# A change to a kernel

A Trainium2 kernel in raw Bass. Each change is traced through the code before it is run; then its result is given, and at the end why.

## The inputs

From the reference program:

~~~python
kernel_name = 'mk_flamingo_gated_d2_seqx_r4_1506d0'
~~~

The reference program's inputs, by name, type and shape:

~~~text
x: float32 [8, 256, 1024]
ctx_4096: float32 [8, 256, 1024]
g_xattn: float32 [2]
g_ffn: float32 [2]
L0_ffn_gate_w: float32 [16, 1024]
L0_ffn_u: float32 [1792, 1024]
L0_ffn_g: float32 [1792, 1024]
L0_ffn_d: float32 [1024, 1792]
L1_xattn_Wq: float32 [1024, 1024]
L1_xattn_bq: float32 [1024]
L1_xattn_Wk: float32 [1024, 1024]
L1_xattn_bk: float32 [1024]
L1_ffn_w_gate: float32 [512, 1024]
L1_ffn_s_wgate: float32 [512]
L1_ffn_w_up: float32 [512, 1024]
L1_ffn_s_wup: float32 [512]
L1_ffn_w_down: float32 [1024, 512]
L1_ffn_s_wdown: float32 [1024]
L1_ffn_inv_gate: float32 [1024]
L1_ffn_inv_up: float32 [1024]
L1_ffn_inv_inter: float32 [512]
~~~

## The kernel

This version passes the check below. Parts that the changes do not touch are left out, as marked.

~~~python
from contextlib import ExitStack, contextmanager
import numpy as np
import concourse.bass as bass
from concourse import mybir
from concourse.alu_op_type import AluOpType as ALU
F32 = mybir.dt.float32
F32R = mybir.dt.float32r
BF16 = mybir.dt.bfloat16
I32 = mybir.dt.int32
U32 = mybir.dt.uint32
ACT = mybir.ActivationFunctionType
AX_X = mybir.AxisListType.X
P = 128
B, L, D = 8, 256, 1024
# ... lines 15 to 36 left out
def at_least(eng, sem, n):
    if not isinstance(n, int) or n > 0:
        eng.wait_ge(sem, n)
# ... lines 40 to 78 left out
def lag_attention(nc, x, ctx, gate, tables, Wq, Wq_home, X, scales_after, produced):
    C = 512
    with ExitStack() as ctx_:
        def sb(name, shape, dt=F32):
            return ctx_.enter_context(nc.sbuf_tensor("la_" + name, shape, dt))
# ... lines 84 to 86 left out
        bank = [ctx_.enter_context(nc.psum_tensor(f"la_bank{i}", [P, 512], F32)) for i in range(8)]
# ... lines 88 to 107 left out
        tg = sb("tg", [P, 1])
# ... lines 109 to 131 left out
        norm = BatchScale(nc, ctx_, "first_ln")
        norm.signal_with(sem)
# ... lines 134 to 158 left out
        def _(sp):
            def load_x(b):
                at_least(sp, x_in, 16 * b)
                sp.dma_start(X[:, bass.ds(2 * b, 2), :], x[bass.ds(b, 1)].rearrange("o (j p) d -> p (o j) d", p=P)).then_inc(x_in, 16)
# ... lines 163 to 169 left out
            sp.dma_start(graw[:], column(gate, 0)).then_inc(s["gate_in"], 16)
# ... lines 171 to 174 left out
            def fill(tile):
                sp.dma_start(produced[bass.ds(tile * P, P), :], zeros[:]).then_inc(s["filled"], 16)
# ... lines 177 to 192 left out
        def _(pool):
            pool.memset(ident[:], 1.0).then_inc(s["pchain"], 1)
            pool.wait_ge(s["pchain"], 1)
            pool.affine_select(out=ident[:], in_=ident[:], compare_op=ALU.is_equal, fill=0.0, base=0,
                               pattern=[[-1, P]], channel_multiplier=1).then_inc(s["consts"], 1)
            pool.memset(no_first[:], 1.0).then_inc(s["pchain"], 1)
            pool.wait_ge(s["pchain"], 2)
            pool.memset(no_first[0:1, :], 0.0).then_inc(s["consts"], 1)
            scales_after.prepare(pool)
            norm.prepare(pool)
            def v_halves(u, b, h):
                pool.wait_ge(v_in[h], 16 * (b + 1))
                pool.tensor_tensor(v_less[:, h, :], v_raw[:, h, 0, :], v_raw[:, h, 1, :], ALU.subtract).then_inc(s["v_fold"], 1)
                pool.tensor_tensor(v_raw[:, h, 0, :], v_raw[:, h, 0, :], v_raw[:, h, 1, :], ALU.add).then_inc(s["v_fold"], 1)
            def q_halves(u):
                pool.wait_ge(s["q_ready"], 2 * u + 2)
                pool.tensor_tensor(q_less[:], q_n[:, 0, :], q_n[:, 1, :], ALU.subtract).then_inc(s["q_fold"], 1)
                pool.tensor_tensor(q_n[:, 0, :], q_n[:, 0, :], q_n[:, 1, :], ALU.add).then_inc(s["q_fold"], 1)
            def w_halves(u, g):
# ... lines 212 to 216 left out
                pool.tensor_tensor(a, a, b, ALU.add).then_inc(s["w_fold"], 1)
            def c_sums(u):
                at_least(pool, s["prods"], 4 * u + 2)
                at_least(pool, s["corr_pe"], 2 * u)
                pool.tensor_tensor(cs[:, 0, :], prod[:, 0, :], prod[:, 1, :], ALU.add).then_inc(s["sums"], 1)
                at_least(pool, s["prods"], 4 * u + 4)
                pool.tensor_tensor(cs[:, 1, :], prod[:, 2, :], prod[:, 3, :], ALU.subtract).then_inc(s["sums"], 1)
            def o_sum(u, i):
# ... lines 225 to 227 left out
                pool.tensor_tensor(osum[:, i, :], oprod[:, a, :], oprod[:, a + 1, :],
                                   ALU.add if i % 2 == 0 else ALU.subtract).then_inc(s["osums"], 1)
# ... lines 230 to 254 left out
        def _(act):
            act.wait_ge(s["gate_in"], 16)
            act.activation(tg[:], graw[:], ACT.Tanh).then_inc(s["tgd"], 1)
            act.wait_ge(s["consts"], 2)
            def normalise(u, b, h, j):
                at_least(act, s["spec_q"], u)
                tile = 2 * b + j
                xs = X[:, bass.ds(tile, 1), halfsl(h)]
                act.wait_ge(norm.ready, b + 1)
                scale, bias = norm.scale[:, bass.ds(tile, 1)], norm.shift[:, bass.ds(tile, 1)]
                act.activation(q_n[:, j, :], xs, ACT.Identity, scale=scale, bias=bias).then_inc(s["q_ready"], 1)
# ... lines 266 to 288 left out
            def exponent(u, c):
                at_least(act, s["maxed"], 4 * u + c + 1)
                at_least(act, s["wtr"], u)
                act.activation(wt[:, c, :], corr[:, c, :], ACT.Exp, bias=neg_max[:, c:c + 1]).then_inc(s["exed"], 1)
            def share(u, c):
                act.wait_ge(s["wrec"], 4 * u + c + 1)
                act.activation(wt[:, c, :], wt[:, c, :], ACT.Identity, scale=wrec[:, c:c + 1]).then_inc(s["wdone"], 1)
# ... lines 296 to 326 left out
        def _(dve):
# ... lines 328 to 335 left out
            def c_products(u, h):
# ... lines 337 to 339 left out
                for i, (qk, vk) in enumerate(((0, 0), (1, 2), (1, 1), (0, 2))):
                    dve.tensor_tensor(prod[:, i, :], bank[qk][:], v_spectrum(u, vk), ALU.mult).then_inc(s["prods"], 1)
            def top_lags(u, earlier, between):
                def finish(c, part):
# ... lines 344 to 350 left out
                    else:
                        dve.reciprocal(wrec[:, c:c + 1], wsum[:, c:c + 1]).then_inc(s["wrec"], 1)
                for c in range(4):
# ... lines 354 to 361 left out
                    dve.tensor_scalar(neg_max[:, c:c + 1], top[:, c, 0:1], -1.0, None, ALU.mult).then_inc(s["maxed"], 1)
# ... lines 363 to 382 left out
            def o_products(u, h):
# ... lines 384 to 386 left out
                for i, two in enumerate(pairs):
                    at_least(dve, s["osums"], 4 * u + (i - 1 if i >= 2 else 0))
                    for k, (vk, bk) in enumerate(two):
                        dve.tensor_tensor(oprod[:, 2 * (i % 2) + k, :], bank[bk][:], v_spectrum(u, vk),
                                          ALU.mult).then_inc(s["oprods"], 1)
            def add(u, b, h, j):
                at_least(dve, s["out_pe"], 2 * u + j + 1)
                xs = X[:, bass.ds(2 * b + j, 1), halfsl(h)]
                dve.scalar_tensor_tensor(out=xs, in0=bank[4 + j][:].rearrange("p (a c) -> p a c", a=1), scalar=tg[:, 0:1], in1=xs,
                                         op0=ALU.mult, op1=ALU.add).then_inc(s[f"added{j}"], 1)
# ... lines 397 to 429 left out
        def _(pe):
            pe.wait_ge(s["tab_in"], 16)
            pe.wait_ge(s["consts"], 1)
# ... lines 433 to 511 left out
class BatchScale:
    LINKS = 2
    STEPS = 8
    def __init__(self, nc, ctx, tag):
        def sb(name, shape):
            return ctx.enter_context(nc.sbuf_tensor(f"{tag}_{name}", shape, F32))
# ... lines 518 to 522 left out
        self.scale, self.shift = (sb(n, [P, TILES]) for n in ("scale", "shift"))
    def signal_with(self, sem):
        self.chain, self.var_ready, self.set, self.links, self.taken, self.ready = (
            sem(f"{self.tag}_{n}") for n in ("chain", "var_ready", "set", "links", "taken", "ready"))
    def prepare(self, pool):
        for column, value in ((self.power, -0.5), (self.eps, EPS), (self.less, -1.0), (self.half, -0.5), (self.more, 1.5), (self.one, 1.0)):
            pool.memset(column, value).then_inc(self.set, 1)
        pool.memset(self.other, 0.0).then_inc(self.taken, 1)
    def on_pool(self, pool, b, n=None):
        n = b if n is None else n
        if isinstance(n, int) and n == 0:
            pool.wait_ge(self.set, 6)
        pool.wait_ge(self.var_ready, n + 1)
        mean, variance = self.mv[:, :, 0], self.mv[:, :, 1]
        def link(i, out, one, two, op):
            pool.tensor_tensor(out, one, two, op).then_inc(self.links, 1)
            pool.wait_ge(self.links, self.STEPS * n + i)
        link(1, self.var, variance, self.eps, ALU.add)
        link(2, self.root, self.var, self.power, ALU.pow)
        link(3, self.step, self.root, self.root, ALU.mult)
        link(4, self.step, self.step, self.var, ALU.mult)
        link(5, self.step, self.step, self.half, ALU.mult)
        link(6, self.step, self.step, self.more, ALU.add)
        link(7, self.now, self.root, self.step, ALU.mult)
        link(8, self.var, mean, self.less, ALU.mult)
        pool.tensor_tensor(self.other, self.half, self.half, ALU.mult).then_inc(self.taken, 1)
        pool.tensor_tensor(self.scale[:, bass.ds(2 * b, 2)], self.now, self.one, ALU.mult)
        pool.tensor_tensor(self.shift[:, bass.ds(2 * b, 2)], self.var, self.now, ALU.mult).then_inc(self.ready, 1)
        pool.wait_ge(self.ready, n + 1)
    def variance(self, dve, X, b, n=None):
        n = b if n is None else n
        dve.memset(self.spare, 0.0)
        for j in range(2):
            for g in range(2):
                x = X[:, bass.ds(2 * b + j, 1), g * 512:(g + 1) * 512].rearrange("p o d -> p (o d)")
                last = dve.bn_stats(self.stats[:, j, g, :], x)
        last.then_inc(self.chain, 1)
        dve.wait_ge(self.chain, n + 1)
        dve.wait_ge(self.taken, n + 1)
        dve.memset(self.spare, 0.0)
        for j in range(2):
            last = dve.bn_aggr(self.mv[:, j, :], self.stats[:, j, :, :].rearrange("p a b -> p (a b)"))
        last.then_inc(self.var_ready, 1)
# ... lines 566 to 568 left out
def merged_part(buffer, n):
    return buffer[:, n // 2, (n % 2) * 512:(n % 2 + 1) * 512]
# ... lines 571 to 575 left out
def route(nc, gate_wT, X, norm, normal, listed, slots, weights, first_tile, Wk, W, M32, bk, bq,
          shift, key_bias, constant):
    with ExitStack() as ctx:
        def sb(name, shape, dt=F32):
            return ctx.enter_context(nc.sbuf_tensor("rt_" + name, shape, dt))
# ... lines 581 to 583 left out
        RING = 4
        bank = [ctx.enter_context(nc.psum_tensor(f"rt_bank{i}", [P, 512], F32)) for i in range(8)]
        xn = sb("xn", [P, RING, D])
# ... lines 587 to 590 left out
        before = sb("before", [P, P])
# ... lines 592 to 615 left out
        by_bias = sb("by_bias", [P, 2, D])
        key_sum = sb("key_sum", [P, KD])
        names = "gw_in consts turned xnT_act xnT_dve logits one xn_ready chain sums_pe slots_ready ex_ready gap_ready hot list_pe b_in wk_in dot by_bias columns key_sum key_hi m_pe m_out".split()
        s = {n: sem(n) for n in names}
        stored = [sem(f"stored{i}") for i in range(RING)]
        norm.signal_with(sem)
        block = ctx.enter_context(nc.Block())
        @block.sync
        def _(sp):
# ... lines 625 to 630 left out
            for t in range(TILES):
                sp.wait_ge(s["xn_ready"], t + 1)
                sp.dma_start(normal[t * P:(t + 1) * P, :], xn[:, t % RING, :]).then_inc(stored[t % RING], 16)
                if t % 2 == 1 and t // 2 + 1 < KD:
                    load_part(t // 2 + 1)
            for i in range(RING):
                sp.wait_ge(stored[i], 16 * (TILES // RING))
        @block.gpsimd
        def _(pool):
            pool.memset(ones[:], 1.0).then_inc(s["one"], 1)
            pool.wait_ge(s["one"], 1)
            pool.affine_select(out=ident[:], in_=ones[:], compare_op=ALU.is_equal, fill=0.0, base=0,
                               pattern=[[-1, P]], channel_multiplier=1).then_inc(s["consts"], 1)
            pool.affine_select(out=before[:], in_=ones[:], compare_op=ALU.is_gt, fill=0.0, base=0,
                               pattern=[[1, P]], channel_multiplier=-1).then_inc(s["consts"], 1)
            pool.iota(expert_i[:], pattern=[[1, EXPERTS]], base=0, channel_multiplier=0,
                      allow_small_or_imprecise_dtypes=True).then_inc(s["consts"], 1)
            pool.iota(token[:], pattern=[[P, TILES]], base=0, channel_multiplier=1,
                      allow_small_or_imprecise_dtypes=True).then_inc(s["consts"], 1)
            pool.iota(count_i[:], pattern=[[1, P]], base=0, channel_multiplier=0,
                      allow_small_or_imprecise_dtypes=True).then_inc(s["consts"], 1)
            norm.prepare(pool)
            norm.on_pool(pool, B - 1, 0)
        @block.scalar
        def _(act):
            def normalise(t):
                if t >= RING:
                    act.wait_ge(s["turned"], t - RING + 1)
                    act.wait_ge(stored[t % RING], 16 * (t // RING))
                if t == TILES - 2:
                    act.wait_ge(norm.ready, 1)
                act.activation(xn[:, t % RING, :], X[:, t, :], ACT.Identity, scale=norm.scale[:, t:t + 1],
                               bias=norm.shift[:, t:t + 1]).then_inc(s["xn_ready"], 1)
# ... lines 664 to 682 left out
        def _(dve):
            norm.variance(dve, X, B - 1, 0)
            dve.memset(key_bias[:, :, 3].bitcast(F32), 0.0)
            dve.wait_ge(s["b_in"], 32)
            dve.tensor_tensor(bb[:], b_raw[:, 0, :], b_raw[:, 1, :], ALU.mult).then_inc(s["dot"], 1)
            dve.wait_ge(s["dot"], 1)
            dve.tensor_reduce(b_sum[:], bb[:], AX_X, ALU.add).then_inc(s["dot"], 1)
            def weigh(v, k):
                w, factor, total = W[v][:, k, :], b_raw[:, v, k:k + 1], by_bias[:, v, :]
                if k == 0:
                    made = dve.tensor_scalar(total, w, factor, None, ALU.mult)
                else:
                    dve.wait_ge(s["by_bias"], KD * v + k)
                    made = dve.scalar_tensor_tensor(out=total, in0=w, scalar=factor, in1=total, op0=ALU.mult, op1=ALU.add)
# ... lines 697 to 705 left out
            def link(ins):
                nonlocal n
                n += 1
                ins.then_inc(s["chain"], 1)
                dve.wait_ge(s["chain"], n)
# ... lines 711 to 720 left out
            dve.wait_ge(s["consts"], 3)
# ... lines 722 to 726 left out
            dve.tensor_tensor(both[:], is_k[0][:], is_k[1][:], ALU.add).then_inc(s["chain"], 1)
            n += 1
            dve.wait_ge(s["ex_ready"], 1)
            link(dve.tensor_scalar(weights[:, :, 0], gap[:], 1.0, None, ALU.add))
            link(dve.reciprocal(weights[:, :, 0], weights[:, :, 0]))
            link(dve.tensor_tensor(weights[:, :, 1], gap[:], weights[:, :, 0], ALU.mult))
# ... lines 733 to 736 left out
            for t in range(TILES):
                link(dve.tensor_tensor(earlier[:, t + 1, :], earlier[:, t, :], column_sum[:, t, :], ALU.add))
            link(dve.tensor_scalar(tiles[:], earlier[:, TILES, :], (P - 1) / 2, 1.0 / P, ALU.add, ALU.mult))
            link(dve.tensor_scalar(tiles[:], tiles[:], MAGIC, MAGIC, ALU.add, ALU.subtract))
            link(dve.tensor_scalar(tiles[:], tiles[:], 1.0, None, ALU.max))
            link(dve.memset(tiles_at[:, 0:1], 0.0))
            for e in range(EXPERTS):
                link(dve.tensor_tensor(tiles_at[:, e + 1:e + 2], tiles_at[:, e:e + 1], tiles[:, e:e + 1], ALU.add))
            dve.tensor_copy(first_tile[:], tiles_at[:])
            link(dve.tensor_tensor(rank[:], rank[:], earlier[:, 0:TILES, :], ALU.add))
            link(dve.scalar_tensor_tensor(out=rank[:], in0=tiles_at[:, 0:EXPERTS].unsqueeze(1).broadcast_to([P, TILES, EXPERTS]),
                                          scalar=float(P), in1=rank[:], op0=ALU.mult, op1=ALU.add))
            for k in range(2):
                link(dve.tensor_tensor(is_k[k][:], is_k[k][:], rank[:], ALU.mult))
                link(dve.tensor_reduce(slot_f[:, :, k], is_k[k][:], AX_X, ALU.add))
# ... lines 752 to 756 left out
            dve.wait_ge(s["consts"], 5)
# ... lines 758 to 761 left out
            dve.tensor_tensor(by_token, by_token, token[:].unsqueeze(2).broadcast_to([P, TILES, 2 * ROW_TILES]), ALU.mult).then_inc(s["hot"], 1)
            for i in range(RING):
                dve.wait_ge(stored[i], 16 * (TILES // RING))
# ... lines 765 to 780 left out
        def _(pe):
            pe.wait_ge(s["consts"], 3)
# ... lines 783 to 786 left out
            def sums():
                pe.wait_ge(s["chain"], 6)
# ... lines 789 to 833 left out
def experts(nc, gate_up, down, normal, listed, produced, first_tile, W, M32, M, features_T, fT, fT_parts):
    with ExitStack() as ctx:
        held = ctx.enter_context(phase_semaphores(nc))
        def sb(name, shape, dt=F32):
            return ctx.enter_context(nc.sbuf_tensor("ex_" + name, shape, dt))
        def sem(name):
            return held("ex_" + name)
        bank = [ctx.enter_context(nc.psum_tensor(f"ex_bank{i}", [P, 512], F32)) for i in range(8)]
# ... lines 842 to 844 left out
        dn = sb("dn", [INTER, SLOTS, D])
        small = sb("small", [P, 4], I32)
        current, nought, spare = small[:, 0:2], small[:, 2:3], small[:, 3:4]
        xr = sb("xr", [P, 2, D])
# ... lines 849 to 851 left out
        y, xs = W[1][:, 0, :], W[1][:, 1, :]
        ident = sb("ident", [P, P])
        names = """one consts current rows_ready rows_held turned xT_act xT_dve gate_done up_half up_done silu_done hT_ready down_done
# ... lines 855 to 867 left out
        def _(sp):
# ... lines 869 to 877 left out
            for e in range(EXPERTS):
                lo, hi = bounds(sp, e)
                with sp.Fori(lo, hi) as g:
                    row = sp.snap(g * P)
                    sp.wait_ge(s["y_dve"], g + 2)
                    sp.dma_start(produced[bass.ds(row, P), :], y[:]).then_inc(s["y_st"], 16)
# ... lines 884 to 887 left out
        def _(pool):
            pool.memset(ident[:], 1.0).then_inc(s["one"], 1)
            pool.wait_ge(s["one"], 1)
            pool.affine_select(out=ident[:], in_=ident[:], compare_op=ALU.is_equal, fill=0.0, base=0,
                               pattern=[[-1, P]], channel_multiplier=1).then_inc(s["consts"], 1)
            made = [0]
            def gather(g, half):
                made[0] += 2
                if isinstance(g, int):
# ... lines 897 to 899 left out
                pool.tensor_tensor(current[:, half:half + 1], listed[:, bass.ds(g, 1)], nought[:], ALU.add).then_inc(s["current"], 1)
                pool.wait_ge(s["current"], reached)
                pool.tensor_tensor(spare[:], nought[:], nought[:], ALU.add).then_inc(s["current"], 1)
                pool.indirect_dma_start(out=xr[:, half, :], out_offset=None, in_=normal,
                                        in_offset=bass.IndirectOffsetOnAxis(ap=current[:, half:half + 1], axis=0)).then_inc(arrived[half], 16)
# ... lines 905 to 923 left out
        def _(act):
# ... lines 925 to 934 left out
            def tile(g):
# ... lines 936 to 938 left out
                if isinstance(g, int) and g < KD:
                    part = merged_columns(g)
                    act.activation(M[0][part], M32[part], ACT.Copy).then_inc(s["m_hi"], 1)
                elif isinstance(g, int):
# ... lines 943 to 956 left out
        def _(dve):
# ... lines 958 to 962 left out
            def hold(g):
                dve.wait_ge(s["rows_ready"], g + 1)
                at_least(dve, s["turned"], 2 * g)
                dve.tensor_copy(xs, xr[:, bass.ds(g % 2, 1), :].rearrange("p o d -> p (o d)")).then_inc(s["rows_held"], 1)
# ... lines 967 to 971 left out
            def tile(g):
                dve.wait_ge(s["silu_done"], g + 1)
                dve.wait_ge(s["up_done"], g + 1)
                dve.tensor_tensor(hT[:], sg[:], bank[1][0:INTER, 0:P], ALU.mult).then_inc(s["hT_ready"], 1)
                rows_out(g + 1)
                hold(g + 2)
                if isinstance(g, int) and g < KD:
# ... lines 979 to 981 left out
                elif isinstance(g, int):
# ... lines 983 to 993 left out
        def _(pe):
            pe.wait_ge(s["consts"], 1)
            def turn(g):
                pe.wait_ge(s["rows_held"], g + 1)
                for k in range(KD):
                    m = pe.transpose(bank[2 + k // 4][:, (k % 4) * P:(k % 4 + 1) * P], xs[:, k * P:(k + 1) * P], ident[:])
# ... lines 1000 to 1028 left out
SCORE_SCALE = float(D) ** -0.5
def context_attention(nc, produced, slots, weights, ffn_gate, features, features_T, M, shift, key_bias, constant, gate, X,
                      after, ffn, xn, xT, fT, fT_parts):
    with ExitStack() as ctx:
        def sb(name, shape, dt=F32):
            return ctx.enter_context(nc.sbuf_tensor("xa_" + name, shape, dt))
# ... lines 1035 to 1039 left out
        bank = [ctx.enter_context(nc.psum_tensor(f"xa_bank{i}", [P, 512], F32)) for i in range(8)]
        norm = BatchScale(nc, ctx, "ln")
        norm.signal_with(sem)
        after.signal_with(sem)
        got = ffn.rows
        gates = sb("gates", [P, 3])
        tg_ffn, tg, half_constant = gates[:, 0:1], gates[:, 1:2], gates[0:2, 2:3]
# ... lines 1047 to 1051 left out
        f = sb("f", [P, 2, D])
# ... lines 1053 to 1058 left out
        row_max, bias, row_sum, row_gain = (small[:, i, :] for i in range(4))
        names = """gate_in consts one tg_done xn_ready turned xT_act xT_dve g_pe g_out s_pe maxed exped p_turned pT_out
                   out_pe added nought at combined row_gate row_pe row_hi row_lo ones fT_in fT_hi fT_lo f_in chain gains""".split()
# ... lines 1062 to 1071 left out
        def _(sp):
            sp.dma_start(tg, column(gate, 1)).then_inc(s["gate_in"], 16)
            sp.dma_start(tg_ffn, column(ffn_gate, 0)).then_inc(s["gate_in"], 16)
# ... lines 1075 to 1082 left out
            for b in range(1, B):
                if b + 1 < B:
                    load_turned(b + 1)
                load_rows(b)
            sp.wait_ge(s["combined"], 4 * B)
            for i in range(2):
                sp.dma_start(got[i][:], ffn.smooth_rows[i]).then_inc(ffn.rows_in[i], 16)
        @block.gpsimd
        def _(pool):
            pool.memset(nought, 0).then_inc(s["nought"], 1)
            pool.wait_ge(s["nought"], 1)
            def gather(b, i):
# ... lines 1095 to 1098 left out
                pool.tensor_tensor(place, slots[:].rearrange("p t k -> p (t k)")[:, bass.ds(n, 1)], nought, ALU.add).then_inc(s["at"], 1)
                pool.wait_ge(s["at"], 2 * n + 1)
                pool.tensor_tensor(spare, nought, nought, ALU.add).then_inc(s["at"], 1)
                pool.indirect_dma_start(out=landing(b, i), out_offset=None, in_=produced,
                                        in_offset=bass.IndirectOffsetOnAxis(ap=place, axis=0)).then_inc(
# ... lines 1104 to 1108 left out
            pool.affine_select(out=ident[:], in_=ident[:], compare_op=ALU.is_equal, fill=0.0, base=0,
                               pattern=[[-1, P]], channel_multiplier=1).then_inc(s["consts"], 1)
            norm.prepare(pool)
            after.prepare(pool)
            gather(1, 0)
            gather(1, 1)
            norm.on_pool(pool, 0)
            gather(1, 2)
            gather(1, 3)
            for b in range(B):
                if b == 1:
                    for i in range(2):
                        pool.dma_start(ffn.held[i][:].rearrange("p (k n) -> p k n", k=KD),
                                       ffn.weights[i].rearrange("(k p) n -> p k n", p=P)).then_inc(ffn.weights_in, 16)
                if b + 1 < B:
                    norm.on_pool(pool, b + 1)
                for i in range(4):
                    if b + 2 < B:
                        gather(b + 2, i)
                if b + 1 < B:
                    after.on_pool(pool, b)
        @block.scalar
        def _(act):
# ... lines 1132 to 1135 left out
            def row_high(b):
                act.wait_ge(s["row_pe"], b + 1)
                at_least(act, s["s_pe"], b)
                act.activation(row[0][:], row_bank, ACT.Identity, bias=half_constant).then_inc(s["row_hi"], 1)
            def g_out(b, m):
                act.wait_ge(s["g_pe"], KD * b + m + 1)
                at_least(act, s["s_pe"], b)
                act.activation(G[:, m, :], bank[2 + m % 2][:, 0:L], ACT.Identity, bias=shift[:, m:m + 1]).then_inc(s["g_out"], 1)
            def normalise(b):
                act.wait_ge(norm.ready, b + 1)
# ... lines 1146 to 1148 left out
                for j in range(2):
                    tile = 2 * b + j
                    act.activation(xn[:, j, :], X[:, tile, :], ACT.Identity, scale=norm.scale[:, tile:tile + 1],
                                   bias=norm.shift[:, tile:tile + 1]).then_inc(s["xn_ready"], 1)
# ... lines 1153 to 1158 left out
            act.wait_ge(s["gate_in"], 32)
            act.activation(tg_ffn, tg_ffn, ACT.Tanh).then_inc(s["tg_done"], 1)
            act.activation(tg, tg, ACT.Tanh).then_inc(s["tg_done"], 1)
            act.wait_ge(s["consts"], 1)
            act.wait_ge(s["row_gate"], 2)
            act.activation(ones[:], ident[0:2, :], ACT.Identity, scale=0.0, bias=1.0).then_inc(s["ones"], 1)
# ... lines 1165 to 1171 left out
            for b in range(B):
                for j in range(2):
                    act.wait_ge(s["maxed"], 2 * b + j + 1)
                    act.activation(prob[:, j, :], bank[4 + j][:, 0:L], ACT.Exp, scale=SCORE_SCALE,
                                   bias=bias[:, j:j + 1]).then_inc(s["exped"], 1)
                if b + 1 < B:
# ... lines 1178 to 1183 left out
                if b + 1 < B:
# ... lines 1185 to 1189 left out
                if b + 2 < B:
                    features_high(b + 2)
        @block.vector
        def _(dve):
            dve.wait_ge(s["tg_done"], 2)
            dve.tensor_scalar(row_gate, row_gate, tg_ffn, None, ALU.mult).then_inc(s["row_gate"], 1)
            dve.tensor_scalar(half_constant, constant[0:2, :], 0.5, None, ALU.mult).then_inc(s["row_gate"], 1)
            dve.wait_ge(s["row_gate"], 2)
            def combine(b, i):
# ... lines 1199 to 1204 left out
                x = X[:, bass.ds(2 * b + i // 2, 1), :].rearrange("p o d -> p (o d)")
                dve.scalar_tensor_tensor(out=x, in0=landing(b, i), scalar=row_gate[:, bass.ds(n, 1)], in1=x,
                                         op0=ALU.mult, op1=ALU.add).then_inc(s["combined"], 1)
# ... lines 1208 to 1212 left out
            def row_low(b):
                dve.wait_ge(s["row_hi"], b + 1)
                at_least(dve, s["s_pe"], b)
                dve.scalar_tensor_tensor(out=row[1][:], in0=row_bank, scalar=half_constant,
                                         in1=row[0][:].bitcast(F32), op0=ALU.add, op1=ALU.subtract).then_inc(s["row_lo"], 1)
# ... lines 1218 to 1227 left out
            norm.variance(dve, X, 0)
# ... lines 1229 to 1234 left out
            for b in range(B):
                dve.wait_ge(s["s_pe"], b + 1)
                for j in range(2):
                    last = dve.tensor_reduce(row_max[:, j:j + 1], bank[4 + j][:, 0:L], AX_X, ALU.max)
                last.then_inc(s["chain"], 1)
                dve.wait_ge(s["chain"], b + 1)
                dve.tensor_scalar(bias, row_max, -SCORE_SCALE, None, ALU.mult).then_inc(s["maxed"], 2)
                if b + 1 < B:
                    row_low(b + 1)
                dve.wait_ge(s["exped"], 2 * b + 2)
                dve.tensor_reduce(row_sum, prob, AX_X, ALU.add).then_inc(s["gains"], 1)
                dve.wait_ge(s["gains"], 3 * b + 1)
                dve.reciprocal(row_sum, row_sum).then_inc(s["gains"], 1)
                dve.wait_ge(s["gains"], 3 * b + 2)
                dve.tensor_scalar(row_gain, row_sum, tg, None, ALU.mult).then_inc(s["gains"], 1)
                if b + 1 < B:
                    dve.wait_ge(s["combined"], 4 * (b + 2))
                    norm.variance(dve, X, b + 1)
                if b + 2 < B:
                    for i in range(4):
                        combine(b + 2, i)
                if b + 1 < B:
                    rows_out(b + 1)
                dve.wait_ge(s["gains"], 3 * b + 3)
                for i in range(4):
                    j, h = i // 2, i % 2
                    dve.wait_ge(s["out_pe"], 4 * b + i + 1)
                    x = X[:, 2 * b + j, h * 512:(h + 1) * 512]
                    dve.scalar_tensor_tensor(out=x, in0=bank[out_bank[i]][:], scalar=row_gain[:, j:j + 1], in1=x,
                                             op0=ALU.mult, op1=ALU.add).then_inc(s["added"], 1)
                if b + 2 < B:
                    features_low(b + 2)
                if b + 1 < B:
                    dve.wait_ge(s["added"], 4 * b + 4)
                    after.variance(dve, X, b)
        @block.tensor
        def _(pe):
            def turn(b):
                pe.wait_ge(s["row_lo"], b + 1)
                pe.wait_ge(s["consts"], 1)
# ... lines 1275 to 1287 left out
            def g_block(b, m):
                at_least(pe, s["g_out"], KD * b + m - 1)
                if m < 2:
                    at_least(pe, s["added"], 4 * (b - 1))
# ... lines 1292 to 1296 left out
            def scores(b):
# ... lines 1298 to 1303 left out
                for j in range(2):
                    at_least(pe, s["added"], 4 * (b - 1) + j + 1)
# ... lines 1306 to 1316 left out
            def outputs(b):
                pe.wait_ge(s["pT_out"], b + 1)
                pe.wait_ge(s["f_in"], 16 * (b + 1))
                for i in range(4):
                    j, h = i // 2, i % 2
                    if i == 2 and b + 1 < B:
# ... lines 1323 to 1331 left out
            for b in range(B):
                if b + 1 < B:
                    row_term(b + 1)
                    g_block(b + 1, 0)
                    g_block(b + 1, 1)
                turn_shares(b)
                if b + 1 < B:
                    for m in range(2, KD):
                        g_block(b + 1, m)
                    turn(b + 1)
                outputs(b)
                if b + 1 < B:
                    scores(b + 1)
HIDDEN = 512
QMAX = 127.0
SWIGLU_LIMIT = 10.0
def row(vector):
    return vector.rearrange("(a b) -> a b", a=1).partition_broadcast(P).rearrange("p a b -> p (a b)")
class Loaded:
    def __init__(self, nc, ctx, weights, smooth_rows):
        self.weights, self.smooth_rows = weights, smooth_rows
        def sb(name, shape, dt):
            return ctx.enter_context(nc.sbuf_tensor("ffn_" + name, shape, dt, side="right"))
        self.held = [sb(f"w{i}", [P, KD * HIDDEN], BF16) for i in range(2)]
        self.rows = [sb(f"row{i}", [P, D], F32) for i in range(2)]
        self.weights_in = ctx.enter_context(nc.semaphore("ffn_weights_in"))
        self.rows_in = [ctx.enter_context(nc.semaphore(f"ffn_rows_in{i}")) for i in range(2)]
def quantised_ffn(nc, ffn, w_down_T, s_gate, s_up, s_down, inv_inter, gate, X, norm, out):
    KH = HIDDEN // P
    with ExitStack() as ctx:
        def sb(name, shape, dt=F32):
            return ctx.enter_context(nc.sbuf_tensor("qf_" + name, shape, dt))
        held = ctx.enter_context(phase_semaphores(nc))
        def sem(name):
            return held("qf_" + name)
        bank = [ctx.enter_context(nc.psum_tensor(f"qf_bank{i}", [P, 512], F32)) for i in range(8)]
        w_g, w_u = ffn.held
        w_d = sb("w_d", [P, KD * HIDDEN], BF16)
        smooth = ffn.rows
        smooth_h = sb("smooth_h", [P, HIDDEN])
        scale_w = [sb("scale_wg", [P, HIDDEN]), sb("scale_wu", [P, HIDDEN])]
        scale_d = sb("scale_wd", [P, D])
        tg = sb("tg", [P, 1])
# ... lines 1375 to 1396 stand in the diff
        vec_in = [sem(f"vec_in{i}") for i in range(6)]
        norm.signal_with(sem)
        block = ctx.enter_context(nc.Block())
        def pipeline(eng, step):
            def one(t):
                step(lambda off: t + off if not isinstance(t, int) or 0 <= t + off < TILES else None)
            for t in range(-3, 3):
                one(t)
            with eng.Fori(3, TILES - 3) as t:
# ... lines 1406 to 1411 stand in the diff
        def _(sp):
            sp.dma_start(tg[:], column(gate, 1)).then_inc(s["gate_in"], 16)
            def load_row(i, t, v):
                sp.dma_start(t[:], row(v)).then_inc(vec_in[i], 16)
            load_row(2, scale_w[0], s_gate)
            load_row(3, scale_w[1], s_up)
            load_row(4, smooth_h, inv_inter)
            load_row(5, scale_d, s_down)
# ... lines 1420 to 1426 stand in the diff
            pool.memset(minus_magic[:], -MAGIC).then_inc(s["consts"], 1)
            pool.memset(plus_magic[:], MAGIC).then_inc(s["consts"], 1)
            pool.memset(ident[:], 1.0).then_inc(s["one"], 1)
# ... lines 1430 to 1452 stand in the diff
                    pool.wait_ge(s["hidden_b"], m + 1)
                    at_least(pool, s["magic_h"], m)
                    pool.tensor_tensor(hs[:], hidden_b[:], smooth_h[:], ALU.mult).then_inc(s["hs"], 1)
# ... lines 1456 to 1471 stand in the diff
                    act.activation(hq[:], hs[:], ACT.Identity, scale=inv_h[:, 0:1], bias=plus_magic[:, 0:1]).then_inc(s["magic_h"], 1)
                if m is not None:
                    act.wait_ge(s["gated"], m + 1)
                    act.activation(bank[4][:], gated[:], ACT.Silu).then_inc(s["silu"], 1)
                if d is not None:
                    act.wait_ge(s["turned_h"], d + 1)
                    at_least(act, s["down_pe"], 2 * d)
                    act.activation(q_h[:].rearrange("p k t -> p (k t)"), bank[6][:], ACT.Identity, bias=minus_magic[:, 0:1]).then_inc(s["qh_ready"], 1)
                if f is not None:
                    for i in range(4):
                        act.wait_ge(s["turned_g"] if i < 2 else s["turned_u"], f + 1)
                        at_least(act, s["gate_pe"] if i < 2 else s["up_pe"], f)
# ... lines 1484 to 1501 stand in the diff
                if isinstance(e, int) and e == 0:
                    dve.wait_ge(vec_in[5], 16)
                    dve.wait_ge(s["tg_done"], 1)
                    dve.tensor_scalar(scale_d[:], scale_d[:], tg[:, 0:1], None, ALU.mult).then_inc(s["scale_d_ready"], 1)
                    dve.wait_ge(s["scale_d_ready"], 1)
# ... lines 1507 to 1514 stand in the diff
                    dve.scalar_tensor_tensor(out=gated[:], in0=bank[4][:], scalar=scale_x[:, bass.ds(m, 1), 0],
                                             in1=scale_w[0][:], op0=ALU.mult, op1=ALU.mult).then_inc(s["gated"], 1)
                if m is not None:
                    dve.wait_ge(s["up_pe"], m + 1)
                    dve.scalar_tensor_tensor(out=up[:], in0=bank[5][:], scalar=scale_x[:, bass.ds(m, 1), 1],
# ... lines 1520 to 1539 stand in the diff
                    dve.wait_ge(s["hchain"], 2 * m + 1)
                    dve.tensor_scalar(scale_h[:, bass.ds(m, 1)], peak_h[:], 1.0 / QMAX, 1e-8, ALU.mult, ALU.max).then_inc(s["hchain"], 1)
                    dve.wait_ge(s["hchain"], 2 * m + 2)
                    dve.memset(spare[:], 0.0)
                    dve.reciprocal(inv_h[:], scale_h[:, bass.ds(m, 1)]).then_inc(s["scale_h"], 1)
            pipeline(dve, step)
        @block.tensor
        def _(pe):
            pe.wait_ge(s["consts"], 3)
            def step(on):
                f, m, d = on(1), on(0), on(-1)
                if isinstance(m, int) and m == 0:
                    pe.wait_ge(ffn.weights_in, 32)
                if isinstance(d, int) and d == 0:
                    pe.wait_ge(s["w_d_in"], 16)
# ... lines 1555 to 1561 stand in the diff
                if d is not None:
                    pe.wait_ge(s["magic_h"], d + 1)
                    at_least(pe, s["y_ready"], 2 * d)
                    for k in range(KH):
                        mm = pe.transpose(bank[6][:, k * P:(k + 1) * P], hq[:, k * P:(k + 1) * P], ident[:])
                    mm.then_inc(s["turned_h"], 1)
                if f is not None:
                    for i, name in enumerate("gu"):
                        pe.wait_ge(s["magic_x"], 2 * f + i + 1)
                        at_least(pe, s["q_ready"], 4 * f)
                        for k in range(KD):
                            mm = pe.transpose(bank[2 * i + k // 4][:, (k % 4) * P:(k % 4 + 1) * P], xq[i][:, k * P:(k + 1) * P], ident[:])
                        mm.then_inc(s["turned_" + name], 1)
                if d is not None:
                    pe.wait_ge(s["qh_ready"], d + 1)
                    for i in range(2):
                        for k in range(KH):
                            mm = pe.matmul(bank[7 - i][:], q_h[:, k, :], w_d[:, k * D + i * 512:k * D + (i + 1) * 512],
                                           start=(k == 0), stop=(k == KH - 1))
                        mm.then_inc(s["down_pe"], 1)
            pipeline(pe, step)
OUTPUT = (B, L, D)
def build(nc, x, ctx, ctx_T, g_xattn, g_ffn, router_T, gate_up, down, Wq, bq, Wk, bk, w_gate_T, w_up_T, w_down_T,
          s_gate, s_up, s_down, inv_gate, inv_up, inv_inter, tables, out):
    normal = nc.dram_tensor("normal", (TILES * P, D), F32, kind="Internal").ap()
    produced = nc.dram_tensor("produced", (MAX_TILES * P, D), F32, kind="Internal").ap()
    with ExitStack() as stack:
        def sb(name, shape, dt=F32):
            return stack.enter_context(nc.sbuf_tensor(name, shape, dt))
        shift = sb("shift", [P, KD])
        key_bias = sb("key_bias", [P, KD, 4], F32R)
        constant = sb("constant", [P, 1])
        X = sb("X", [P, TILES, D])
        running = BatchScale(nc, stack, "running_ln")
        with ExitStack() as projection:
            def with_guest(name, guest):
                at = -(-nc.sbuf_base // 32) * 32
                owner = projection.enter_context(nc.sbuf_tensor(name, [P, KD, D], F32R))
                return owner, nc.alloc_sbuf_tensor_at(guest, [P, KD, D], F32, offset=at)
            M_hi, Wq_home = with_guest("M_hi", "Wq")
            lag_attention(nc, x, ctx, g_xattn, tables, Wq, Wq_home, X, running, produced)
            M_lo, M32 = with_guest("M_lo", "M32")
            slots = projection.enter_context(nc.sbuf_tensor("slots", [P, TILES, 2], U32))
            weights = projection.enter_context(nc.sbuf_tensor("weights", [P, TILES, 2], F32))
            first_tile = projection.enter_context(nc.sbuf_tensor("first_tile", [P, EXPERTS + 1], I32))
            with ExitStack() as lists:
                listed = lists.enter_context(nc.sbuf_tensor("listed", [P, ROW_TILES], I32))
                at = -(-nc.sbuf_base // 32) * 32
                W = [Wq_home, lists.enter_context(nc.sbuf_tensor("Wk", [P, KD, D], F32))]
                def quarter(name, i, dt=F32):
                    return nc.alloc_sbuf_tensor_at(name, [P, KD, L], dt, offset=at + i * 2 * D * 4)
                xn = W[1][:, 0:2, :]
                fT, fT_parts, xT = quarter("fT", 1), [quarter("fT_high", 2, F32R), quarter("fT_low", 1, F32R)], quarter("xT", 3)
                route(nc, router_T, X, running, normal, listed, slots, weights, first_tile, Wk, W, M32, bk, bq,
                      shift, key_bias, constant)
                experts(nc, gate_up, down, normal, listed, produced, first_tile, W, M32, [M_hi, M_lo], ctx_T, fT, fT_parts)
                ffn = Loaded(nc, stack, (w_gate_T, w_up_T), (row(inv_gate), row(inv_up)))
                context_attention(nc, produced, slots, weights, g_ffn, ctx, ctx_T, [M_hi, M_lo], shift, key_bias, constant, g_xattn, X, running, ffn,
                                  xn, xT, fT, fT_parts)
        quantised_ffn(nc, ffn, w_down_T, s_gate, s_up, s_down, inv_inter, g_ffn, X, running, out)
def kernel(**inputs):
# ... lines 1623 to 1630 left out
    laid_out = {
# ... lines 1632 to 1634 left out
        "down": a["L0_ffn_d"].reshape(D, EXPERTS, INTER).transpose(1, 2, 0),
        "Wq": a["L1_xattn_Wq"], "bq": columns(a["L1_xattn_bq"]), "Wk": a["L1_xattn_Wk"], "bk": columns(a["L1_xattn_bk"]),
        "w_gate_T": a["L1_ffn_w_gate"].T, "w_up_T": a["L1_ffn_w_up"].T, "w_down_T": a["L1_ffn_w_down"].T,
# ... lines 1638 to 1649 left out
~~~

## The check

Each version is built for the chip and then run in the instruction-level simulator with its race detector on. The run must end, and the outputs must be finite and agree with the reference within bounds. A version can fail by a data race, a semaphore race, a deadlock, NaN or inf, wrong values, a read of memory that it has not written, or a refusal by the build. The simulator fills memory that was never written with NaN and refuses most reads of bytes that still belong to an earlier tile.

## Change 1, to the kernel above

~~~diff
--- before.py
+++ after.py
@@ -1375,22 +1375,23 @@
         ident = sb("ident", [P, P])
         minus_magic = sb("minus_magic", [P, 1])
         plus_magic = sb("plus_magic", [P, 1])
-        xf = sb("xf", [P, D], BF16)
-        xs = [sb("xs_g", [P, D]), sb("xs_u", [P, D])]
+        xf = sb("xf", [P, 2, D], BF16)
+        xs = [sb("xs_g", [P, 2, D]), sb("xs_u", [P, 2, D])]
         xq = [sb("xq_g", [P, D]), sb("xq_u", [P, D])]
         q = [sb("q_g", [P, KD, P], BF16), sb("q_u", [P, KD, P], BF16)]
-        peak, inv_x = (sb(n, [P, 2]) for n in ("peak", "inv_x"))
+        peak = sb("peak", [P, 2])
+        inv_x = sb("inv_x", [P, 2, 2])
         scale_x = sb("scale_x", [P, TILES, 2])
         gated, up = (sb(n, [P, HIDDEN]) for n in ("gated", "up"))
-        hidden_b = sb("hidden_b", [P, HIDDEN], BF16)
+        product, hidden_b = (sb(n, [P, HIDDEN], BF16) for n in ("product", "hidden_b"))
         hs = sb("hs", [P, HIDDEN])
         hq = sb("hq", [P, HIDDEN])
         peak_h, inv_h = (sb(n, [P, 1]) for n in ("peak_h", "inv_h"))
         spare = sb("spare", [P, 1])
         scale_h = sb("scale_h", [P, TILES])
         q_h = sb("q_h", [P, KH, P], BF16)
-        y = sb("y", [P, D])
-        final = sb("final", [P, D])
+        y = sb("y", [P, 2, D])
+        final = sb("final", [P, 2, D])
         names = """gate_in w_d_in scale_d_ready one consts tg_done xf_ready xg_ready xu_ready chain scale_ready magic_x turned_g turned_u q_ready gate_pe up_pe gated silu up hidden hidden_b hs hchain scale_h magic_h
                    turned_h qh_ready down_pe y_ready added stored""".split()
         s = {n: sem(n) for n in names}
@@ -1406,6 +1407,8 @@
                 one(t)
             for t in range(TILES - 3, TILES + 2):
                 one(t)
+        def turn_of(buffer, t):
+            return tile_of(buffer, t % 2)
         def tile_of(tensor, t):
             return tensor[:, bass.ds(t, 1), :].rearrange("p o d -> p (o d)")
         @block.sync
@@ -1420,7 +1423,7 @@
             ov = out.rearrange("b (j p) d -> (b j) p d", p=P)
             with sp.Fori(0, TILES) as t:
                 sp.wait_ge(s["added"], t + 1)
-                sp.dma_start(ov[bass.ds(t, 1)].rearrange("o p d -> p (o d)"), final[:]).then_inc(s["stored"], 16)
+                sp.dma_start(ov[bass.ds(t, 1)].rearrange("o p d -> p (o d)"), turn_of(final, t)).then_inc(s["stored"], 16)
             sp.wait_ge(s["stored"], 16 * TILES)
         @block.gpsimd
         def _(pool):
@@ -1430,23 +1433,27 @@
             pool.wait_ge(s["one"], 1)
             pool.affine_select(out=ident[:], in_=ident[:], compare_op=ALU.is_equal, fill=0.0, base=0,
                                pattern=[[-1, P]], channel_multiplier=1).then_inc(s["consts"], 1)
-            pool.dma_start(w_d[:].rearrange("p (k n) -> p k n", k=KH), w_down_T.rearrange("(k p) n -> p k n", p=P)).then_inc(s["w_d_in"], 16)
-            norm.prepare(pool)
             for i in range(2):
                 pool.wait_ge(ffn.rows_in[i], 16)
             def step(on):
                 a, m, e = on(2), on(0), on(-2)
-                if isinstance(a, int) and a == 2:
-                    norm.on_pool(pool, B - 1, 0)
                 if a is not None:
                     for i, ready in enumerate(("xg_ready", "xu_ready")):
+                        if isinstance(a, int) and a == 0 and i == 1:
+                            continue
                         pool.wait_ge(s["xf_ready"], a + 1)
-                        at_least(pool, s["magic_x"], 2 * (a - 1) + i + 1 if not (isinstance(a, int) and a == 0) else 0)
-                        pool.tensor_tensor(xs[i][:], xf[:], smooth[i][:], ALU.mult).then_inc(s[ready], 1)
+                        at_least(pool, s["magic_x"], 2 * (a - 2) + i + 1)
+                        if isinstance(a, int) and a == 1 and i == 1:
+                            pool.wait_ge(s["xu_ready"], 1)
+                        pool.tensor_tensor(turn_of(xs[i], a), turn_of(xf, a), smooth[i][:], ALU.mult).then_inc(s[ready], 1)
+                if isinstance(a, int) and a == 1:
+                    pool.dma_start(w_d[:].rearrange("p (k n) -> p k n", k=KH), w_down_T.rearrange("(k p) n -> p k n", p=P)).then_inc(s["w_d_in"], 16)
+                    norm.prepare(pool)
+                    norm.on_pool(pool, B - 1, 0)
                 if e is not None:
                     pool.wait_ge(s["y_ready"], 2 * e + 2)
-                    at_least(pool, s["stored"], 16 * e)
-                    pool.tensor_tensor(final[:], y[:], tile_of(X, e), ALU.add).then_inc(s["added"], 1)
+                    at_least(pool, s["stored"], 16 * (e - 1))
+                    pool.tensor_tensor(turn_of(final, e), turn_of(y, e), tile_of(X, e), ALU.add).then_inc(s["added"], 1)
                 if m is not None:
                     if isinstance(m, int) and m == 0:
                         pool.wait_ge(vec_in[4], 16)
@@ -1456,16 +1463,14 @@
             pipeline(pool, step)
         @block.scalar
         def _(act):
-            act.wait_ge(s["gate_in"], 16)
-            act.activation(tg[:], tg[:], ACT.Tanh).then_inc(s["tg_done"], 1)
-            act.wait_ge(s["consts"], 3)
             def step(on):
                 a, f, m, d = on(3), on(1), on(0), on(-1)
                 if f is not None:
                     for i in range(2):
                         act.wait_ge(s["scale_ready"], f + 1)
                         at_least(act, s[("turned_g", "turned_u")[i]], f)
-                        act.activation(xq[i][:], xs[i][:], ACT.Identity, scale=inv_x[:, i:i + 1], bias=plus_magic[:, 0:1]).then_inc(s["magic_x"], 1)
+                        act.activation(xq[i][:], turn_of(xs[i], f), ACT.Identity, scale=turn_of(inv_x, f)[:, i:i + 1],
+                                       bias=plus_magic[:, 0:1]).then_inc(s["magic_x"], 1)
                 if d is not None:
                     act.wait_ge(s["scale_h"], d + 1)
                     at_least(act, s["turned_h"], d)
@@ -1484,18 +1489,26 @@
                         act.activation(q[i // 2][:, 4 * (i % 2):4 * (i % 2) + 4, :].rearrange("p k t -> p (k t)"), bank[i][:],
                                        ACT.Identity, bias=minus_magic[:, 0:1]).then_inc(s["q_ready"], 1)
                 if a is not None:
-                    at_least(act, s["xg_ready"], a)
-                    at_least(act, s["xu_ready"], a)
+                    at_least(act, s["xg_ready"], a - 1)
+                    at_least(act, s["xu_ready"], a - 1)
                     if not isinstance(a, int) or a >= TILES - 2:
                         act.wait_ge(norm.ready, 1)
-                    act.activation(xf[:], tile_of(X, a), ACT.Identity,
+                    act.activation(turn_of(xf, a), tile_of(X, a), ACT.Identity,
                                    scale=norm.scale[:, bass.ds(a, 1)], bias=norm.shift[:, bass.ds(a, 1)]).then_inc(s["xf_ready"], 1)
+                if isinstance(a, int) and a == 1:
+                    act.wait_ge(s["gate_in"], 16)
+                    act.activation(tg[:], tg[:], ACT.Tanh).then_inc(s["tg_done"], 1)
+                    act.wait_ge(s["consts"], 3)
             pipeline(act, step)
         @block.vector
         def _(dve):
-            norm.variance(dve, X, B - 1, 0)
+            dve.wait_ge(ffn.rows_in[1], 16)
+            dve.wait_ge(s["xf_ready"], 1)
+            dve.tensor_tensor(turn_of(xs[1], 0), turn_of(xf, 0), smooth[1][:], ALU.mult).then_inc(s["xu_ready"], 1)
             def step(on):
                 a, m, e = on(2), on(0), on(-2)
+                if isinstance(a, int) and a == 1:
+                    norm.variance(dve, X, B - 1, 0)
                 if isinstance(m, int) and m == 0:
                     dve.wait_ge(vec_in[2], 16)
                     dve.wait_ge(vec_in[3], 16)
@@ -1507,8 +1520,8 @@
                 if e is not None:
                     for i in range(2):
                         dve.wait_ge(s["down_pe"], 2 * e + i + 1)
-                        at_least(dve, s["added"], e)
-                        dve.scalar_tensor_tensor(out=y[:, i * 512:(i + 1) * 512], in0=bank[7 - i][:], scalar=scale_h[:, bass.ds(e, 1)],
+                        at_least(dve, s["added"], e - 1)
+                        dve.scalar_tensor_tensor(out=turn_of(y, e)[:, i * 512:(i + 1) * 512], in0=bank[7 - i][:], scalar=scale_h[:, bass.ds(e, 1)],
                                                  in1=scale_d[:, i * 512:(i + 1) * 512], op0=ALU.mult, op1=ALU.mult).then_inc(s["y_ready"], 1)
                 if m is not None:
                     dve.wait_ge(s["gate_pe"], m + 1)
@@ -1520,20 +1533,20 @@
                                              in1=scale_w[1][:], op0=ALU.mult, op1=ALU.mult).then_inc(s["up"], 1)
                     dve.wait_ge(s["silu"], m + 1)
                     dve.wait_ge(s["up"], m + 1)
-                    dve.tensor_tensor(bank[5][:], bank[4][:], up[:], ALU.mult).then_inc(s["hidden"], 1)
+                    dve.tensor_tensor(product[:], bank[4][:], up[:], ALU.mult).then_inc(s["hidden"], 1)
                     dve.wait_ge(s["hidden"], m + 1)
                     at_least(dve, s["hs"], m)
-                    dve.tensor_scalar(hidden_b[:], bank[5][:], SWIGLU_LIMIT, -SWIGLU_LIMIT, ALU.min, ALU.max).then_inc(s["hidden_b"], 1)
+                    dve.tensor_scalar(hidden_b[:], product[:], SWIGLU_LIMIT, -SWIGLU_LIMIT, ALU.min, ALU.max).then_inc(s["hidden_b"], 1)
                 if a is not None:
                     for i, ready in enumerate(("xg_ready", "xu_ready")):
                         dve.wait_ge(s[ready], a + 1)
-                        dve.tensor_reduce(peak[:, i:i + 1], xs[i][:], AX_X, ALU.max, apply_absolute_value=True).then_inc(s["chain"], 1)
+                        dve.tensor_reduce(peak[:, i:i + 1], turn_of(xs[i], a), AX_X, ALU.max, apply_absolute_value=True).then_inc(s["chain"], 1)
                     dve.wait_ge(s["chain"], 3 * a + 2)
                     scale_now = scale_x[:, bass.ds(a, 1), :].rearrange("p o c -> p (o c)")
                     dve.tensor_scalar(scale_now, peak[:], 1.0 / QMAX, 1e-8, ALU.mult, ALU.max).then_inc(s["chain"], 1)
                     dve.wait_ge(s["chain"], 3 * a + 3)
                     dve.memset(spare[:], 0.0)
-                    dve.reciprocal(inv_x[:], scale_now).then_inc(s["scale_ready"], 1)
+                    dve.reciprocal(turn_of(inv_x, a), scale_now).then_inc(s["scale_ready"], 1)
                 if m is not None:
                     dve.wait_ge(s["hs"], m + 1)
                     dve.tensor_reduce(peak_h[:], hs[:], AX_X, ALU.max, apply_absolute_value=True).then_inc(s["hchain"], 1)
@@ -1555,7 +1568,7 @@
                 if m is not None:
                     for i, (w, done) in enumerate(((w_g, "gate_pe"), (w_u, "up_pe"))):
                         pe.wait_ge(s["q_ready"], 4 * m + 2 * i + 2)
-                        at_least(pe, s[("hidden", "hidden_b")[i]], m)
+                        at_least(pe, s[("hidden", "up")[i]], m)
                         for k in range(KD):
                             mm = pe.matmul(bank[4 + i][:], q[i][:, k, :], w[:, k * HIDDEN:(k + 1) * HIDDEN], start=(k == 0), stop=(k == KD - 1))
                         mm.then_inc(s[done], 1)
~~~

### Trace

1. Hunks in order.
 - Buffers: `xf`, `xs`, `y` and `final` become two-slot; `inv_x` becomes [P,2,2]; bf16 `product` is new.
 - `turn_of(buffer, t)` picks slot t%2.
 - SP: stores `turn_of(final, t)`, still on `stored`.
 - Pool: the `w_d` load, `norm.prepare` and `norm.on_pool` move to a==1. Tile 0's up product is skipped. The `magic_x` wait becomes 2(a-2)+i+1 and the `stored` wait 16*(e-1).
 - Act: the tanh and consts waits move after a==1. The `xf` waits become a-1.
 - DVE: makes tile 0's up product, moves `norm.variance` to a==1, waits on `added` e-1, and writes the product to SBUF instead of bank 5.
 - PE: bank 5 waits on `up` instead of `hidden_b`.

2. Start-up, with 16 tiles (8*256/128). Act runs a=0 at t=-3, a=1 at t=-2, and f=0 at t=-1. Pool and DVE run a=0 at t=-2 and a=1 at t=-1. DVE first waits `rows_in[1]`≥16 and `xf_ready`≥1. Act's `xf` for tile 0 needs no `norm.ready`, since only a≥14 waits for it. DVE then raises `xu_ready` to 1. Pool does `xg` for tile 0, then `xg` for tile 1.

3. Can the two incrementers of `xu_ready` confuse a wait? Pool's first increment is for a=1, i=1, and sits behind `pool.wait_ge(s["xu_ready"], 1)`. Value 1 can therefore only be DVE's and value 2 only Pool's. The two are ordered.

4. Does the moved norm work form a cycle? Pool at a=1 needs `xf_ready`≥2. Act gives that at t=-2 with `at_least(..., 0)`, which is no wait. Pool then runs `prepare` (`set` 6, `taken` 1) and waits `var_ready`≥1. DVE finishes its a=0 reduction from `xg_ready` 1 and `xu_ready` 1, enters `variance`, waits `taken`≥1, and raises `var_ready`. Act reaches its consts wait with `consts` 3 owed only by Pool's opening instructions. Nothing in the chain waits on itself. The first read of `plus_magic` is f=0 at t=-1, after Act's `consts` wait at t=-2. `tg` is awaited by DVE at e=0 through `tg_done`. The `w_d` load goes out at t=-1, and PE waits `w_d_in` at d=0.

5. `xf` slot reuse. Act writing tile a overwrites a-2. It waits `xg_ready`≥a-1 and `xu_ready`≥a-1, meaning tiles 0..a-2 are consumed. For a=2 that is 1 and 1, which includes DVE's own read of tile 0. Covered.

6. `xs` slot reuse. Pool writing tile a must follow Act's read of tile a-2. Act raises `magic_x` to 2f+1 for gate and 2f+2 for up, so with f=a-2 the wait 2(a-2)+i+1 is exact. At a=2 it is 1 and 2, and at a=15 it is 27 and 28. The DVE reduction of a-2 precedes `scale_ready`, which Act awaited before that read. `inv_x` slot a%2 is rewritten by DVE only after `xg_ready` and `xu_ready` reach a+1, and those increments lie behind the same `magic_x` counts.

7. Bank 5. PE at m waits `up`≥m, and the `up` increment is carried by the `scalar_tensor_tensor` that reads bank 5. Nothing reads or writes bank 5 afterwards, because the product now goes to `product`. Bank 4 is last read by the `product` multiply, which raises `hidden`, and PE waits `hidden`≥m. The multiply has one PSUM input and an SBUF output. Rounding to bf16 before the clamp does not change the result, because ±10 is exact in bf16. `product` is rewritten for m+1 after DVE has waited `hs`≥m+1, which follows `hidden_b`.

8. `y`. DVE at e waits `added`≥e-1, so Pool has read tiles 0..e-2, and slot e%2 last held e-2. Pool's increments of `added` come from one engine on successive adds. The count is right.

9. `final`. Pool at e overwrites the slot of tile e-2, so store e-2 must have finished reading. Its guard is `at_least(pool, s["stored"], 16 * (e - 1))`. If stores finished in order, 16(e-1) would mean stores 0..e-2. Is any other store in flight at that moment?

10. SP's loop is `sp.wait_ge(s["added"], t + 1)` followed by the DMA with `.then_inc(s["stored"], 16)`. SP never waits on `stored` inside the loop. Run by hand:
 - e=0 (t=2): wait -16, an int, so skipped; slot 0 written; `added`=1; SP issues store 0.
 - e=1 (t=3, first trip of `Fori`): wait 0; slot 1 written; `added`=2; SP may issue store 1 while store 0 is still moving.
 - e=2 (t=4): wait 16, to protect slot 0. Store 0 and store 1 can both be outstanding, each adding 16 to `stored`.

11. Can store 1 contribute to the 16? The Trainium skill's DMA page says the 16 is made of separate increments from engines that finish independently, that completion on one issuing engine is not FIFO, and that with two DMAs in flight on one semaphore a wait can pass before the earlier one has landed. So 15 from store 0 and 1 from store 1, or all 16 from store 1, satisfy the wait. Pool then writes `final` slot 0 while store 0 may still be reading it.

12. Does some other wait order store 0 before store 1's issue? Before the change, Pool waited `stored`≥16*e before add e. For e=1 that was 16, so store 0 had finished before `added` reached 2 and store 1 could be issued. Only one store was ever outstanding. The new count removes that serialisation. Between add 1 and add 2 Pool waits on `y_ready`, `hidden_b`, `xf_ready` and `magic_x`; none of them comes from SP or from a store. The suspicion stands.

13. A middle trip, e=8: the wait is 112, with stores 6 and 7 possibly both open, so the same ambiguity holds. The last, e=15, waits 224 with stores 13 and 14 open. SP's final wait of 256 is the full total and unambiguous. Elsewhere this kernel keeps shared counts single-flight or splits them per slot: `route` has `stored[t % RING]`, and `load_x` waits `x_in` before each load.

14. Remaining places. `vec_in` and `rows_in` are per load. Growth is about 2+8+4+4+1 KiB per partition, in a phase entered after the `projection` stack has closed, so space is no concern. The DVE up product takes SBUF operands, legal for that engine.

15. Weighing. The new start order, the slot counts of `xf`, `xs`, `inv_x` and `y`, and the PSUM hand-over all close. `stored` does not: from e=2 one wait can be met by increments of two unordered DMAs. The possible overwrite of `final` follows from that same wait, so the ambiguous wait comes first. The forecast is a semaphore race on `stored`, with the data race on `final` as its consequence.

Verdict before the run: it fails with a semaphore race (chance of passing: 9 in 100).

### Result

The version failed with a semaphore race.

~~~text
SemaphoreRace: Pool (I-11318) waits for semaphore $196 qf_stored >= 16, which can be met by SP (I-9905) (incremented it to 16) and also by SP (I-9905) (incremented it to 32): on hardware the wait may pass after either.
~~~

## Trying a fix

Steps 10 to 12 found this: Pool's `qf_stored` >= 16 can be met at 16 or 32 by SP's single store instruction, I-9905, in different trips. A repair must order successive stores; SP waiting before each issue does so without choosing a semaphore inside `Fori`.

~~~diff
--- before.py
+++ after.py
@@ -1424,4 +1424,5 @@
             with sp.Fori(0, TILES) as t:
                 sp.wait_ge(s["added"], t + 1)
+                sp.wait_ge(s["stored"], 16 * t)
                 sp.dma_start(ov[bass.ds(t, 1)].rearrange("o p d -> p (o d)"), turn_of(final, t)).then_inc(s["stored"], 16)
             sp.wait_ge(s["stored"], 16 * TILES)
~~~

Store t now starts only after stores 0 to t-1 have raised `stored` to 16t. Store e-1 therefore increments after everything that Pool's wait for 16(e-1) counts, and slot e%2 is free. Both slots remain, so Pool can fill one while the other is stored. The first SP wait is for zero and each later one needs only issued stores, so no cycle appears. A second fault hidden behind this message is the main risk, and a small one. Chance of passing: 90 in 100.

The patched version passed the check.

The pass confirms that ordering the stores removes the fault with both `final` slots kept; the patched version was not run on a chip. It cures the fault, and gives up the overlap of one store with the next. "A repair must order successive stores" is too strong: one semaphore per slot would also make each wait unambiguous and let two stores overlap. No run tested that form, and the printed code shows no further place to mend.

## Why change 1 failed

The rule is that a count waited for below the total names a transfer only if no increment outside the counted ones can arrive in their stead. An increment is safe when it is ordered after the wait or after the increments counted. The Trainium skill's DMA page agrees: engines finish independently, and one semaphore shared by two open DMAs can pass early.

Before the change, Pool's `16 * e` guard held back the next `added`, and so the next store.

A chip can be harmed: an early pass lets Pool overwrite a slot that store 0 is still reading (not run).

The trace in hindsight. The forecast was right. Steps 10 to 12 decided it. Recounted: e=8 gives 112, e=15 gives 224, the total is 256; `magic_x` at a=15 gives 27 and 28.

One clause of step 11 is false: all 16 cannot come from store 1 alone. Both stores cover 128 partitions on the same 16 engines, and on each engine the increment of store 1 lands after that of store 0. The split of 15 from store 0 and 1 from store 1 is possible, so the step's conclusion stands.

One statement in step 2 is false: the test is `not isinstance(a, int) or a >= TILES - 2`, so Act waits on `norm.ready` at every trip of the `Fori`, where a runs from 6 to 15, and not only from 14. Tile 0 still needs no wait, so the start-up argument stands. Step 12's list of Pool's waits leaves out `magic_h`, which Act raises, so its conclusion stands too. Step 13's general remark is too broad: `context_attention` has two loads in flight on `gate_in`, which is safe because only their total of 32 is awaited. Step 14's "a phase entered after the `projection` stack has closed" agrees with the indentation of `quantised_ffn`.

The patched version keeps the new start order, the two-slot `xf`, `xs`, `inv_x`, `y` and `final`, and `product`, so the closings of steps 3 to 8 hold in the simulator. The second fault named, the overwrite of `final`, is closed as well: Pool's guard is unchanged, but each store now starts after the earlier ones have finished, so 16(e-1) means that stores 0 to e-2 are done.

To carry over. When a buffer filled for DMA stores goes from one slot to two and the wait on the stores is relaxed by one, check whether two stores can now be in flight on one semaphore; if so, a count that a later open store can help to reach no longer tells which store finished. The same holds for any transfers that share a semaphore.
